# A change to a kernel

A Trainium2 kernel in raw Bass. Each change is traced through the code before it is run; then its result is given, and at the end why.

## The inputs

From the reference program:

~~~python
kernel_name = 'mk_adaln_d2_jaxref_r4_fc2bb1'
~~~

The reference program's inputs, by name, type and shape:

~~~text
L0_attn_x: float32 [4, 1024, 256]
L0_attn_wq_w: float32 [256, 256]
L0_attn_wq_b: float32 [256]
L0_attn_wk_w: float32 [256, 256]
L0_attn_wk_b: float32 [256]
L0_attn_wv_w: float32 [256, 256]
L0_attn_wv_b: float32 [256]
L0_attn_wo_w: float32 [256, 256]
L0_attn_wo_b: float32 [256]
L0_attn_qn_w: float32 [16]
L0_attn_kn_w: float32 [16]
L0_ffn_gate_v: float32 [8, 256]
L0_ffn_gate_g: float32 [8]
L0_ffn_gate_b: float32 [8]
L0_ffn_w1_v: float32 [8, 1024, 256]
L0_ffn_w1_g: float32 [8, 1024]
L0_ffn_b1: float32 [8, 1024]
L0_ffn_w2_v: float32 [8, 256, 1024]
L0_ffn_w2_g: float32 [8, 256]
L0_ffn_b2: float32 [8, 256]
L0_c: float32 [4, 256]
L0_wmod: float32 [256, 1536]
L1_attn_Wqkv: float32 [256, 768]
L1_attn_bqkv: float32 [768]
L1_attn_Wproj: float32 [256, 256]
L1_attn_bproj: float32 [256]
L1_ffn_ln_g: float32 [256]
L1_ffn_ln_b: float32 [256]
L1_ffn_rW: float32 [256, 8]
L1_ffn_rb: float32 [8]
L1_ffn_W1: float32 [8, 256, 512]
L1_ffn_b1: float32 [8, 512]
L1_ffn_W2: float32 [8, 512, 256]
L1_ffn_b2: float32 [8, 256]
L1_c: float32 [4, 256]
L1_wmod: float32 [256, 1536]
~~~

## The kernel

This version passes the check below. Parts that the changes do not touch are left out, as marked.

~~~python
from contextlib import ExitStack
import numpy as np
import concourse.bass as bass
from concourse import mybir
ACT = mybir.ActivationFunctionType
ALU = mybir.AluOpType
AX = mybir.AxisListType
F32 = mybir.dt.float32
BF16 = mybir.dt.bfloat16
F16 = mybir.dt.float16
U32 = mybir.dt.uint32
I32 = mybir.dt.int32
P = 128
B, L, D = 4, 1024, 256
N_TOK = B * L
TILES = N_TOK // P
TPB = L // P
DC = D // P
HEADS, HD = 16, 16
# ... lines 20 to 22 left out
EXPERTS = 8
ROWS = 256
XT = 2 * N_TOK // ROWS + EXPERTS
EPS = 1e-5
NEG = -1e30
SLOTS = 6
KROWS = SLOTS * HD
KAUG = KROWS + 3
QK = 4
HALF = 512
HT = HALF // P
def constants():
# ... lines 35 to 48 left out
    ang = (np.arange(L, dtype=np.float32)[None, :] * inv[(r % HD) // 2][:, None]).astype(np.float32)
# ... lines 50 to 52 left out
class Program:
# ... lines 54 to 56 left out
    def sb(self, ctx, name, shape, dt=F32):
        return ctx.enter_context(self.nc.sbuf_tensor(name, shape, dt))
    def ps(self, ctx, name, shape, dt=F32):
        return ctx.enter_context(self.nc.psum_tensor(name, shape, dt))
    def sem(self, ctx, name):
        handle = ctx.enter_context(self.nc.semaphore(name))
        ctx.callback(lambda: self.nc.gpsimd.sem_clear(handle))
        return handle
# ... lines 65 to 80 left out
    def resident(self, ctx):
        self.x = self.sb(ctx, "x_res", [P, TILES, D])
        self.ident = self.sb(ctx, "ident", [P, P])
# ... lines 84 to 87 left out
        self.mod_col = self.sb(ctx, "mod_col", [P, 2, 12, B])
# ... lines 89 to 91 left out
        self.mod_d = nc.dram_tensor("mod_d", (P, 2, 4, B, D), F32, kind="Internal").ap()
        self.parts_d = nc.dram_tensor("parts_d", (2, 3, QK * P, N_TOK), BF16, kind="Internal").ap()
        self.v_d = nc.dram_tensor("v_d", (2, N_TOK, 2 * D), F32, kind="Internal").ap()
    def setup(self):
        nc, d = self.nc, self.dram
        with ExitStack() as ctx:
            cT = self.sb(ctx, "cT", [P, 2, DC, B])
            sT = self.sb(ctx, "sT", [P, 2, DC, B])
            sgm = self.sb(ctx, "sgm", [P, 2, DC, B])
            sbc = self.sb(ctx, "sbc", [P, 2, DC, B, P])
# ... lines 102 to 104 left out
            mod_row = self.sb(ctx, "mod_row", [P, 2, 4, B, D])
# ... lines 106 to 121 left out
            with nc.Block() as block:
                @block.sync
                def _(sp):
# ... lines 125 to 129 left out
                    sp.dma_start(self.ident[:, :], d["c_ident"]).then_inc(const_in, 16)
# ... lines 131 to 138 left out
                def _(pool):
                    pool.memset(ones[:, :], 1.0).then_inc(ones_set, 1)
                    pool.wait_ge(const_in, 48)
                    pool.tensor_copy(self.ident_bf[:, :], self.ident[:, :]).then_inc(cast, 1)
                    pool.tensor_copy(self.ident_h[:, :], self.ident[:, :]).then_inc(cast, 1)
# ... lines 144 to 150 left out
                def _(dve):
                    dve.wait_ge(sig, 1)
                    nc.vector.tensor_tensor(sT[:, :, :, :], cT[:, :, :, :], sgm[:, :, :, :], ALU.mult).then_inc(silu, 1)
                    dve.wait_ge(silu, 1)
                    dve.wait_ge(ones_set, 1)
                    for l in range(2):
                        for c in range(DC):
                            for b in range(B):
                                nc.vector.tensor_scalar(sbc[:, l, c, b, :], ones[:, :], sT[:, l, c, b:b + 1], None, ALU.mult).then_inc(spread, 1)
                    for l in range(2):
                        dve.wait_ge(col_mm, l + 1)
                        cols = pcol[:, l, 0:12 * B].rearrange("p (m b) -> p m b", b=B)
                        nc.vector.tensor_copy(self.mod_col[:, l, :, :], cols).then_inc(mod_ch, 1)
                        dve.wait_ge(mod_ch, 2 * l + 1)
                        ca = self.mod_col[:, l, :, :].rearrange("p (g six) b -> p g six b", six=6)[:, :, 2:4, :]
                        nc.vector.tensor_scalar(ca, ca, 1.0, None, ALU.add).then_inc(mod_ch, 1)
                    n = 0
                    for l in range(2):
                        for kind in range(4):
                            for bp in range(B // 2):
# ... lines 171 to 173 left out
                                if kind >= 2:
                                    nc.vector.tensor_scalar(dst, src, float(kind - 2), None, ALU.add).then_inc(row_ev, 1)
                                else:
                                    dve.wait_ge(row_ev, n)
                                    m = 4 + 3 * (l * 4 + kind * 2 + bp)
                                    nc.vector.tensor_scalar(gtmp[:, :, :], src, 0.0, 2.0, ALU.is_ge, ALU.mult).then_inc(mod_ch, 1)
                                    dve.wait_ge(mod_ch, m + 1)
                                    nc.vector.tensor_scalar(gtmp[:, :, :], gtmp[:, :, :], -1.0, None, ALU.add).then_inc(mod_ch, 1)
                                    dve.wait_ge(mod_ch, m + 2)
                                    nc.vector.tensor_tensor(dst, gtmp[:, :, :], src, ALU.mult).then_inc(mod_ch, 1)
                                    dve.wait_ge(mod_ch, m + 3)
                                    nc.vector.scalar_tensor_tensor(out=dst, in0=dst, scalar=0.25, in1=gtmp[:, :, :], op0=ALU.max, op1=ALU.mult).then_inc(row_ev, 1)
                                n += 1
                @block.tensor
                def _(pe):
                    pe.wait_ge(silu, 1)
                    for l in range(2):
                        for m in range(12):
                            for c in range(DC):
                                mm = nc.tensor.matmul(pcol[:, l, m * B:(m + 1) * B], wmod[:, l, c, m * P:(m + 1) * P], sT[:, l, c, :],
                                                      start=(c == 0), stop=(c == DC - 1))
                        mm.then_inc(col_mm, 1)
                    pe.wait_ge(spread, 2 * DC * B)
                    n = 0
                    for l in range(2):
                        for kind, at in enumerate((2, 5, 3, 4)):
                            for bp in range(B // 2):
                                if n >= 4:
                                    pe.wait_ge(row_ev, n - 3)
                                for bb in range(2):
                                    for c in range(DC):
                                        mm = nc.tensor.matmul(prow[:, n % 4, bb * D:(bb + 1) * D], sbc[:, l, c, 2 * bp + bb, :],
                                                              wmod[:, l, c, at * D:(at + 1) * D], start=(c == 0), stop=(c == DC - 1))
                                mm.then_inc(row_mm, 1)
                                n += 1
    def project(self, layer):
        nc, d = self.nc, self.dram
        rope = layer == 1
        with ExitStack() as ctx:
# ... lines 213 to 253 stand in the diff
                    with nc.allow_non_contiguous_dma(reason="bias and norm columns"):
                        if rope:
                            sp.dma_start(w[:, :, :], d["L1_attn_Wqkv"].rearrange("(c p) n -> p c n", p=P)).then_inc(w_in, 16)
                            sp.dma_start(bias[:, :], d["L1_attn_bqkv"][0:2 * D].rearrange("(c p) -> p c", p=P)).then_inc(w_in, 16)
                            sp.dma_start(bv[:, :], d["L1_attn_bqkv"][2 * D:3 * D].partition_broadcast(P)).then_inc(w_in, 16)
                            sp.dma_start(cs[:, :, :], d["c_rope"]).then_inc(w_in, 16)
                            sp.dma_start(aux[:, :], d["c_swap"]).then_inc(w_in, 16)
                        else:
                            for j, n in enumerate("qkv"):
                                sp.dma_start(w[:, :, j * D:(j + 1) * D], d[f"L0_attn_w{n}_wT"].rearrange("(c p) n -> p c n", p=P)).then_inc(w_in, 16)
                            for j, n in enumerate("qk"):
                                sp.dma_start(bias[:, 2 * j:2 * j + 2], d[f"L0_attn_w{n}_b"].rearrange("(c p) -> p c", p=P)).then_inc(w_in, 16)
                            sp.dma_start(bv[:, :], d["L0_attn_wv_b"].partition_broadcast(P)).then_inc(w_in, 16)
# ... lines 267 to 414 stand in the diff
            if layer == 0:
                ks = list(range(max(0, i - 1), i + 1))
                for h0 in range(0, HG, 4 // len(ks)):
                    out.append((i, range(h0, h0 + 4 // len(ks)), ks, 0))
            else:
                n = i + 1
                per = 4 if n == 1 else 2 if n == 2 else 1
                for h0 in range(0, HG, per):
                    out.append((i, range(h0, h0 + per), list(range(0, min(n, 4))), 0))
                    if n > 4:
                        out.append((i, range(h0, h0 + per), list(range(4, n)), 1))
        return out
    def exp_units(self, layer):
        out = []
        for c in range(2):
            unit = []
            for j in range(TPB):
                lo, hi = j, (TPB if layer else j + 2)
                lo, hi = max(lo, 4 * c), min(hi, 4 * c + 4)
                if lo < hi:
                    unit.append((j, (lo - 4 * c) * P, (hi - 4 * c) * P))
            out.append(unit)
        return out
    def attend(self, layer):
        nc = self.nc
        with ExitStack() as ctx:
            T = f"a{layer}_"
            SETS = 4
            sb = lambda n, s, t=F32: self.sb(ctx, T + n, s, t)
            sem = lambda n: self.sem(ctx, T + n)
            Ks = [sb(f"Ks{i}", [KAUG, HG, L], BF16) for i in range(SETS)]
            Qs = [sb(f"Qs{i}", [KAUG, HG, L], BF16) for i in range(SETS)]
            V4 = [sb(f"V4{i}", [P, TPB, HG, 2 * HD]) for i in range(SETS)]
            NP = 4
            probs = sb("probs", [P, NP, 2, HALF])
            mx = sb("mx", [P, 2, HG, TPB])
            nm = sb("nm", [P, HG * TPB])
            nmr = sb("nmr", [HG * TPB, P])
            nmp = sb("nmp", [HG * TPB, 3, P], BF16)
            oT = sb("oT", [P, HALF])
# ... lines 455 to 475 left out
            def load(sp, par, b, hg):
                pd = self.parts_d[layer]
                row = lambda base: bass.ds(hg * (HG * HD) + base, HG * HD)
                for dst, base, slots in ((Qs[par], 0, SLOT_Q), (Ks[par], D, SLOT_K)):
                    for s, part in enumerate(slots):
                        src = pd[part, row(base), bass.ds(b * L, L)].rearrange("(g e) n -> e g n", e=HD)
                        sp.dma_start(dst[s * HD:(s + 1) * HD, :, :], src).then_inc(kq_in[par], 16)
                vsrc = self.v_d[layer][bass.ds(b * L, L), bass.ds(hg * (HG * 2 * HD), HG * 2 * HD)].rearrange("(t p) n -> p t n", p=P)
# ... lines 484 to 488 left out
            def pe_max(pe, par, s, u):
                i, hs, ks, part = maxu[u]
# ... lines 491 to 493 left out
                for n, h in enumerate(hs):
                    o = n * cols
                    diag = i in ks
                    mm = nc.tensor.matmul(pmx[:, u % 2, o:o + cols], Qs[par][0:KROWS, h, i * P:(i + 1) * P],
                                          Ks[par][0:KROWS, h, ks[0] * P:ks[0] * P + cols], start=True, stop=not diag, skip_group_check=True)
                    if diag and layer:
                        mm = nc.tensor.matmul(pmx[:, u % 2, o + cols - P:o + cols], self.ident_bf[:, :], mask[:, 0, :], start=False, stop=True, skip_group_check=True)
                    elif diag:
                        mm = nc.tensor.matmul(pmx[:, u % 2, o:o + cols], self.ident_bf[:, :], mask[:, 0, 2 * P - cols:2 * P], start=False, stop=True, skip_group_check=True)
                mm.then_inc(s_done, 1)
            def pe_nmT(pe, s):
                pe.wait_ge(nm_ready, s + 1)
                nc.tensor.transpose(pms[0:HG * TPB, 0:P], nm[:, :], self.ident[:, :]).then_inc(nmT_done, 1)
            def pe_st(pe, par, s, u):
# ... lines 508 to 510 left out
                for hh in range(2):
                    h = 2 * pr + hh
                    out = pst[:, 2 * (u % 2) + hh, :]
                    g0, g1 = c * HALF + q0, c * HALF + q1
                    diag = j * P - c * HALF if layer else q0
                    masked = (0 <= diag) if layer else True
                    mm = nc.tensor.matmul(out[:, q0:q1], Ks[par][:, h, j * P:(j + 1) * P], Qs[par][:, h, g0:g1], start=True, stop=not masked, skip_group_check=True)
                    if masked and layer:
                        mm = nc.tensor.matmul(out[:, diag:diag + P], self.ident_bf[:, :], mask[:, 1, :], start=False, stop=True, skip_group_check=True)
                    elif masked:
                        m0 = g0 - j * P
                        mm = nc.tensor.matmul(out[:, q0:q1], self.ident_bf[:, :], mask[:, 1, m0:m0 + q1 - q0], start=False, stop=True, skip_group_check=True)
                mm.then_inc(st_done, 1)
            def pe_pv(pe, par, s, v):
# ... lines 525 to 528 left out
                for h in range(HG):
                    mm = nc.tensor.matmul(pacc[32 * h:32 * h + 32, q0:q1], V4[par][:, j, h, :], probs[:, (2 * v + h // 2) % NP, h % 2, q0:q1],
                                          start=(k == 0), stop=(k == len(halves[c]) - 1), skip_group_check=True)
                mm.then_inc(pv_done, 1)
            def pe_oT(pe, s, c):
                pe.wait_ge(acc_out, 2 * s + c + 1)
                for t in range(4):
                    tr = nc.tensor.transpose(pms[:, t * P:(t + 1) * P], oT[:, t * P:(t + 1) * P], self.ident[:, :])
                tr.then_inc(oT_done, 1)
            seq = []
            for v in range(NV):
                seq += [("st", 2 * v), ("st", 2 * v + 1)]
                if v:
                    seq.append(("pv", v - 1))
                if v == len(halves[0]) + 1:
                    seq.append(("oT", 0))
            seq.append(("pv", NV - 1))
# ... lines 546 to 556 left out
            def pe_body(pe, par, s, maxes):
                for kind, a in plan:
                    if kind == "st":
                        pe_st(pe, par, s, a)
                    elif kind == "pv":
                        pe_pv(pe, par, s, a)
                    elif kind == "oT":
# ... lines 564 to 567 left out
                    elif maxes and kind == "max":
                        pe_max(pe, (par + 1) % SETS, s + 1, a)
                    elif maxes and kind == "nmT":
                        pe.wait_ge(norm_done, 2 * s + 2)
                        pe_nmT(pe, s + 1)
            def dve_max(dve, s, u):
                i, hs, ks, part = maxu[u]
# ... lines 575 to 577 left out
                nc.vector.tensor_reduce(mx[:, part, hs[0]:hs[0] + len(hs), i], src, AX.X, ALU.max).then_inc(m_done, 1)
# ... lines 579 to 678 left out
    def out_project(self, layer):
        nc, d = self.nc, self.dram
        with ExitStack() as ctx:
# ... lines 682 to 686 left out
            at = sb("at", [P, 2, D])
# ... lines 688 to 690 left out
            ptr = self.ps(ctx, T + "ptr", [P, 2, 512])
            py = self.ps(ctx, T + "py", [P, 2, 512])
            w_in, copied, tr_done, aT_ready, y_done, y_ch, x_done = (sem(n) for n in ("w_in", "copied", "tr_done", "aT_ready", "y_done", "y_ch", "x_done"))
            wname, bname = ("L0_attn_wo_wT", "L0_attn_wo_b") if layer == 0 else ("L1_attn_Wproj", "L1_attn_bproj")
            with nc.Block() as block:
# ... lines 696 to 709 left out
                def _(pe):
                    pe.wait_ge(w_in, 48)
                    with pe.Fori(0, TILES // 2) as r:
                        for par in range(2):
                            t = 2 * r + par
                            pe.wait_ge(copied, t + 1)
                            for c in range(DC):
                                tr = nc.tensor.transpose(ptr[:, par, c * P:(c + 1) * P], at[:, par, c * P:(c + 1) * P], self.ident[:, :])
# ... lines 718 to 720 left out
                            for c in range(DC):
                                mm = nc.tensor.matmul(py[:, par, 0:D], aT[:, par, c, :], wo[:, c, :], start=(c == 0), stop=(c == DC - 1))
                            mm.then_inc(y_done, 1)
                @block.vector
                def _(dve):
                    dve.wait_ge(w_in, 48)
                    dve.sem_inc(x_done, 2)
                    with dve.Fori(0, B) as b:
                        with dve.Fori(0, TPB // 2) as r:
                            for par in range(2):
# ... lines 731 to 737 left out
                                xt = self.x[:, bass.ds(t, 1), :].rearrange("p a d -> p (a d)")
                                nc.vector.tensor_tensor(xt, xt, y[:, par, :], ALU.add).then_inc(x_done, 1)
    def moe(self, layer):
        nc = self.nc
        with ExitStack() as ctx:
# ... lines 743 to 746 left out
            NH = self.NH
# ... lines 748 to 754 left out
            self.slot = self.sb(ctx, T + "slot", [P, 2, TILES], U32)
# ... lines 756 to 768 left out
    def moe_weights(self, layer):
# ... lines 770 to 773 left out
        with ExitStack() as ctx:
# ... lines 775 to 778 left out
            sq = sb("sq", [P, 2048])
# ... lines 780 to 789 left out
            sq1, ss1, sq2, ss2, root, w2_scaled, hi1, lo1, hi2, lo2, ch, gsq, gss, groot, zeroed = (
# ... lines 791 to 793 left out
            with nc.Block() as block:
# ... lines 795 to 845 left out
                def _(pe):
# ... lines 847 to 850 left out
                    for c in range(DC):
                        mm = nc.tensor.matmul(pgs[:, 0:EXPERTS], ones[:, :], sq[:, c * EXPERTS:(c + 1) * EXPERTS], start=(c == 0), stop=(c == DC - 1))
# ... lines 853 to 910 left out
            stats = sb("stats", [P, HT, nc.vector.BN_STATS_DIM])
            mv = sb("mv", [P, HT, 2])
            sd = sb("sd", [P, HT])
            rstd = sb("rstd", [P, HT])
            eps = sb("eps", [P, 1])
# ... lines 916 to 919 left out
            ptr = self.ps(ctx, T + "ptr", [P, 2, 512])
# ... lines 921 to 923 left out
            stats_seen = sem("stats_seen")
# ... lines 925 to 1034 left out
            at = sb("at", [P, TILES])
# ... lines 1036 to 1146 left out
    def moe_tiles(self, layer):
# ... lines 1148 to 1150 left out
        with ExitStack() as ctx:
# ... lines 1152 to 1161 left out
            py = self.ps(ctx, T + "py", [P, 2, 512])
# ... lines 1163 to 1166 left out
            G = NH // 2
# ... lines 1168 to 1343 left out
~~~

## The check

Each version is built for the chip and then run in the instruction-level simulator with its race detector on. The run must end, and the outputs must be finite and agree with the reference within bounds. A version can fail by a data race, a semaphore race, a deadlock, NaN or inf, wrong values, a read of memory that it has not written, or a refusal by the build. The simulator fills memory that was never written with NaN and refuses most reads of bytes that still belong to an earlier tile.

## Change 1, to the kernel above

~~~diff
--- before.py
+++ after.py
@@ -213,41 +213,65 @@
             T = f"p{layer}_"
             sb = lambda n, s, t=F32: self.sb(ctx, T + n, s, t)
             sem = lambda n: self.sem(ctx, T + n)
+            HEADS_CH = P // HD
             w = sb("w", [P, DC, 3 * D])
             bias = sb("bias", [P, QK])
             nw = sb("nw", [P, 2])
             bv = sb("bv", [P, D])
             aux = sb("aux", [P, P])
             cs = sb("cs", [P, 2, L]) if rope else None
-            stats = sb("stats", [P, HT, nc.vector.BN_STATS_DIM])
-            mv = sb("mv", [P, HT, 2])
-            sd = sb("sd", [P, HT])
-            rstd = sb("rstd", [P, HT])
+            stats = sb("stats", [P, 2, nc.vector.BN_STATS_DIM])
+            mv = sb("mv", [P, 4, 2])
+            sd = sb("sd", [P, 4])
+            rstd = sb("rstd", [P, 4])
             eps = sb("eps", [P, 1])
             modb = sb("modb", [P, 2, DC])
-            xn = sb("xn", [P, 2, HT, D])
+            xn = sb("xn", [P, 4, D])
             hT = sb("hT", [P, 2, DC, HALF])
-            u = sb("u", [P, 2, HALF])
-            sq = sb("sq", [P, 2, HALF])
-            rn = sb("rn", [P, 2, HALF])
-            un = sb("un", [P, 2, HALF])
+            raw = sb("raw", [P, 2, HALF]) if not rope else None
+            u = sb("u", [P, 4, HALF])
+            side = sb("side", [P, 2, HALF])
+            rn = sb("rn", [P, 2, HALF]) if rope else sb("rn", [P, 4, HT * HEADS_CH])
+            wide = sb("wide", [P, HALF]) if not rope else None
+            un = sb("un", [P, 4, HALF])
             rem = sb("rem", [P, 2, HALF])
-            part = sb("part", [P, 2, QK, 3, HALF], BF16)
+            part = sb("part", [P, 4, 3, HALF], BF16)
             vt = sb("vt", [P, 2, HT, HEADS, 2 * HD])
             ptr = self.ps(ctx, T + "ptr", [P, 2, 512])
             pqk = self.ps(ctx, T + "pqk", [P, 2, 512])
             pax = self.ps(ctx, T + "pax", [P, 2, 512])
             pv = self.ps(ctx, T + "pv", [P, 2, 512])
-            w_in, vt_set, sd_ready, rstd_ready, rn_ready = (sem(n) for n in ("w_in", "vt_set", "sd_ready", "rstd_ready", "rn_ready"))
-            ln, modc = sem("ln"), sem("modc")
-            xn_ready, tr_done, h_ready, qk_done, v_done = (sem(n) for n in ("xn_ready", "tr_done", "h_ready", "qk_done", "v_done"))
-            u_ready, sq_ready, aux_done, post, un_ready = (sem(n) for n in ("u_ready", "sq_ready", "aux_done", "post", "un_ready"))
-            hi_ready, rem_ready, mid_ready, lo_ready, v_ready = (sem(n) for n in ("hi_ready", "rem_ready", "mid_ready", "lo_ready", "v_ready"))
-            part_out = [sem("part_out0"), sem("part_out1")]
+            w_in, vt_set = sem("w_in"), sem("vt_set")
+            stats_ready, stats_seen, mv_ready, sd_ready, rstd_ready = (sem(n) for n in ("stats_ready", "stats_seen", "mv_ready", "sd_ready", "rstd_ready"))
+            xn_ready, tr_done, mod_ready, h_ready, qk_done, v_done, v_ready = (sem(n) for n in ("xn_ready", "tr_done", "mod_ready", "h_ready", "qk_done", "v_done", "v_ready"))
+            raw_ready, u_ready, side_ready, aux_done, mean_ready, rn_ready = (sem(n) for n in ("raw_ready", "u_ready", "side_ready", "aux_done", "mean_ready", "rn_ready"))
+            rms_ready, wide_ready, spread_done = sem("rms_ready"), sem("wide_ready"), sem("spread_done")
+            un_ready, hi_ready, rem_ready, mid_ready, lo_ready = (sem(n) for n in ("un_ready", "hi_ready", "rem_ready", "mid_ready", "lo_ready"))
+            part_out = [sem(f"part_out{i}") for i in range(4)]
             v_out = [sem("v_out0"), sem("v_out1")]
-            stats_seen = sem("stats_seen")
-            weights = 16 * (9 if not rope else 5)
-            POST = 2 if rope else 3
+            constants_in = 16 * (9 if not rope else 5)
+            UNITS = 2 * QK
+            AHEAD = 6
+            HIGH = 3 if rope else 5
+            LAST = HIGH + 2
+            def unit(b, k, behind):
+                q = k - behind
+                if q < 0:
+                    b, q = b - 1, q + UNITS
+                elif q >= UNITS:
+                    b, q = b + 1, q - UNITS
+                if isinstance(b, int) and not 0 <= b < B:
+                    return None
+                return b, q
+            def run(eng, slot):
+                for k in range(-AHEAD, UNITS):
+                    slot(0, k)
+                with eng.Fori(1, B - 1) as b:
+                    for k in range(UNITS):
+                        slot(b, k)
+                for k in range(UNITS + LAST + 1):
+                    slot(B - 1, k)
+            used = lambda count: not isinstance(count, int) or count > 0
             with nc.Block() as block:
                 @block.sync
                 def _(sp):
@@ -267,148 +291,230 @@
                             sp.dma_start(nw[:, 0:1], d["qn_rep"].rearrange("(p a) -> p a", a=1)).then_inc(w_in, 16)
                             sp.dma_start(nw[:, 1:2], d["kn_rep"].rearrange("(p a) -> p a", a=1)).then_inc(w_in, 16)
                             sp.dma_start(aux[:, :], d["c_heads"]).then_inc(w_in, 16)
-                    for half in range(2):
-                        sp.sem_inc(v_out[half], 16)
-                        sp.sem_inc(part_out[half], 16)
                     pd = self.parts_d[layer].rearrange("s (c p) n -> p c s n", p=P)
                     vd = self.v_d[layer].rearrange("(t p) n -> p t n", p=P)
                     with sp.Fori(0, B) as b:
-                        for half in range(2):
-                            n = 2 * b + half
-                            sp.wait_ge(v_ready, HT * n + HT)
-                            sp.dma_start(vd[:, bass.ds(n * HT, HT), :], vt[:, half, :, :, :].rearrange("p t h e -> p t (h e)")).then_inc(v_out[half], 16)
-                            sp.wait_ge(lo_ready, QK * n + QK)
-                            for ch in range(QK):
-                                sp.dma_start(pd[:, ch, :, bass.ds(n * HALF, HALF)], part[:, half, ch, :, :]).then_inc(part_out[half], 16)
+                        for q in range(UNITS):
+                            n, half = UNITS * b + q, q // QK
+                            sp.wait_ge(lo_ready, n + 1)
+                            sp.dma_start(pd[:, q % QK, :, bass.ds((2 * b + half) * HALF, HALF)], part[:, q % 4, :, :]).then_inc(part_out[q % 4], 16)
+                            if q % QK == QK - 1:
+                                sp.wait_ge(v_ready, n + 1)
+                                sp.dma_start(vd[:, bass.ds((2 * b + half) * HT, HT), :], vt[:, half, :, :, :].rearrange("p t h e -> p t (h e)")).then_inc(v_out[half], 16)
                     for half in range(2):
-                        sp.wait_ge(v_out[half], 16 * B + 16)
-                        sp.wait_ge(part_out[half], 16 * QK * B + 16)
+                        sp.wait_ge(v_out[half], 16 * B)
+                    for i in range(4):
+                        sp.wait_ge(part_out[i], 16 * 2 * B)
                 @block.gpsimd
                 def _(pool):
                     pool.memset(vt[:, :, :, :, HD + 1:2 * HD], 0.0).then_inc(vt_set, 1)
                     pool.memset(vt[:, :, :, :, HD:HD + 1], 1.0).then_inc(vt_set, 1)
                     pool.memset(eps[:, :], EPS).then_inc(vt_set, 1)
+                    pool.wait_ge(w_in, constants_in)
+                    def slot(b, k):
+                        if not rope and (at := unit(b, k, 1)):
+                            n, q = UNITS * at[0] + at[1], at[1]
+                            pool.wait_ge(u_ready, n + 1)
+                            if used(n - 1):
+                                pool.wait_ge(aux_done, n - 1)
+                            nc.gpsimd.tensor_tensor(side[:, q % 2, :], u[:, q % 4, :], u[:, q % 4, :], ALU.mult).then_inc(side_ready, 1)
+                        if rope and (at := unit(b, k, 1)):
+                            n, q = UNITS * at[0] + at[1], at[1]
+                            half = q // QK
+                            pool.wait_ge(u_ready, n + 1)
+                            if used(n - 1):
+                                pool.wait_ge(un_ready, n - 1)
+                            nc.gpsimd.tensor_tensor(side[:, q % 2, :], u[:, q % 4, :], cs[:, 0, half * HALF:(half + 1) * HALF], ALU.mult).then_inc(side_ready, 1)
+                        if at := unit(b, k, LAST):
+                            n, q = UNITS * at[0] + at[1], at[1]
+                            pool.wait_ge(mid_ready, n + 1)
+                            nc.gpsimd.tensor_tensor(part[:, q % 4, 2, :], rem[:, q % 2, :], part[:, q % 4, 1, :], ALU.subtract).then_inc(lo_ready, 1)
+                    run(pool, slot)
                 @block.vector
                 def _(dve):
-                    dve.wait_ge(w_in, weights)
+                    dve.wait_ge(w_in, constants_in)
                     dve.wait_ge(vt_set, 2)
-                    with dve.Fori(0, B) as b:
-                        for half in range(2):
-                            n = 2 * b + half
-                            xt = lambda t: self.x[:, bass.ds(TPB * b + HT * half + t, 1), :].rearrange("p a d -> p (a d)")
-                            K = 2 * HT
-                            for t in range(HT):
-                                nc.vector.bn_stats(stats[:, t, :], xt(t)).then_inc(ln, 1)
-                            dve.wait_ge(ln, K * n + HT)
+                    def slot(b, k):
+                        norm = unit(b, k, -AHEAD)
+                        if norm:
+                            n, q = UNITS * norm[0] + norm[1], norm[1]
+                            nc.vector.bn_stats(stats[:, q % 2, :], self.x[:, bass.ds(n, 1), :].rearrange("p a d -> p (a d)")).then_inc(stats_ready, 1)
+                        if at := unit(b, k, 1):
+                            n, q = UNITS * at[0] + at[1], at[1]
+                            half, t = q // QK, q % QK
+                            dve.wait_ge(v_done, n + 1)
+                            if t == 0 and used(at[0]):
+                                dve.wait_ge(v_out[half], 16 * at[0])
+                            nc.vector.tensor_tensor(vt[:, half, t, :, 0:HD], pv[:, q % 2, 0:D].rearrange("p (h e) -> p h e", e=HD),
+                                                    bv[:, :].rearrange("p (h e) -> p h e", e=HD), ALU.add).then_inc(v_ready, 1)
+                            if not rope:
+                                dve.wait_ge(raw_ready, n + 1)
+                                if used(n - 3):
+                                    dve.wait_ge(un_ready, n - 3)
+                                nc.vector.tensor_scalar(u[:, q % 4, :], raw[:, q % 2, :], 1e4, -1e4, ALU.min, ALU.max).then_inc(u_ready, 1)
+                        if norm:
+                            n, q = UNITS * norm[0] + norm[1], norm[1]
+                            dve.wait_ge(stats_ready, n + 1)
                             dve.sem_inc(stats_seen, 1)
-                            for t in range(HT):
-                                nc.vector.bn_aggr(mv[:, t, :], stats[:, t, :]).then_inc(ln, 1)
-                            dve.wait_ge(ln, K * n + 2 * HT)
+                            nc.vector.bn_aggr(mv[:, q % 4, :], stats[:, q % 2, :]).then_inc(mv_ready, 1)
+                        if not rope and (at := unit(b, k, 5)):
+                            n, q = UNITS * at[0] + at[1], at[1]
+                            ch = q % QK
+                            dve.wait_ge(spread_done, n + 1)
+                            if used(n - 3):
+                                dve.wait_ge(rem_ready, n - 3)
+                            nc.vector.scalar_tensor_tensor(out=un[:, q % 4, :], in0=u[:, q % 4, :], scalar=nw[:, ch // 2:ch // 2 + 1], in1=pax[:, 1, :],
+                                                           op0=ALU.mult, op1=ALU.mult).then_inc(un_ready, 1)
+                        if at := unit(b, k, HIGH + 1):
+                            n, q = UNITS * at[0] + at[1], at[1]
+                            dve.wait_ge(hi_ready, n + 1)
+                            if used(n - 1):
+                                dve.wait_ge(lo_ready, n - 1)
+                            nc.vector.tensor_tensor(rem[:, q % 2, :], un[:, q % 4, :], part[:, q % 4, 0, :], ALU.subtract).then_inc(rem_ready, 1)
+                        if at := unit(b, k, 2):
+                            n, q = UNITS * at[0] + at[1], at[1]
+                            half = q // QK
+                            dve.wait_ge(aux_done, n + 1)
+                            if not rope:
+                                nc.vector.tensor_scalar(rn[:, q % 4, :], pax[:, 0, 0:HT * HEADS_CH], 1.0 / HD, EPS, ALU.mult, ALU.max).then_inc(mean_ready, 1)
+                            else:
+                                nc.vector.tensor_tensor(rn[:, q % 2, :], pax[:, q % 2, :], cs[:, 1, half * HALF:(half + 1) * HALF], ALU.mult).then_inc(mean_ready, 1)
+                        if not rope and (at := unit(b, k, 3)):
+                            n, q = UNITS * at[0] + at[1], at[1]
+                            dve.wait_ge(rms_ready, n + 1)
+                            nc.vector.reciprocal(rn[:, q % 4, :], rn[:, q % 4, :]).then_inc(rn_ready, 1)
+                        if at := unit(b, k, 1 - AHEAD):
+                            n, q = UNITS * at[0] + at[1], at[1]
                             dve.wait_ge(sd_ready, n + 1)
-                            nc.vector.reciprocal(rstd[:, :], sd[:, :]).then_inc(rstd_ready, 1)
+                            nc.vector.reciprocal(rstd[:, q % 4:q % 4 + 1], sd[:, q % 4:q % 4 + 1]).then_inc(rstd_ready, 1)
+                        if rope and (at := unit(b, k, 2)):
+                            n, q = UNITS * at[0] + at[1], at[1]
+                            dve.wait_ge(side_ready, n + 1)
+                            dve.wait_ge(mean_ready, n + 1)
+                            if used(n - 3):
+                                dve.wait_ge(rem_ready, n - 3)
+                            nc.vector.tensor_tensor(un[:, q % 4, :], side[:, q % 2, :], rn[:, q % 2, :], ALU.add).then_inc(un_ready, 1)
+                        if at := unit(b, k, 1 - AHEAD):
+                            n, q = UNITS * at[0] + at[1], at[1]
                             dve.wait_ge(rstd_ready, n + 1)
-                            for t in range(HT):
-                                nc.vector.tensor_scalar(xn[:, half, t, :], xt(t), mv[:, t, 0:1], rstd[:, t:t + 1], ALU.subtract, ALU.mult).then_inc(xn_ready, 1)
-                            for t in range(HT):
-                                dve.wait_ge(v_done, HT * n + t + 1)
-                                if t == 0:
-                                    dve.wait_ge(v_out[half], 16 * b + 16)
-                                nc.vector.tensor_tensor(vt[:, half, t, :, 0:HD], pv[:, t % 2, 0:D].rearrange("p (h e) -> p h e", e=HD),
-                                                        bv[:, :].rearrange("p (h e) -> p h e", e=HD), ALU.add).then_inc(v_ready, 1)
-                                m = QK * n + t
-                                ch, g = t, t % 2
-                                if not rope:
-                                    dve.wait_ge(qk_done, m + 1)
-                                    nc.vector.tensor_scalar(un[:, g, :], pqk[:, g, :], bias[:, ch:ch + 1], 1e4, ALU.add, ALU.min).then_inc(post, 1)
-                                    dve.wait_ge(post, POST * m + 1)
-                                    nc.vector.tensor_scalar(u[:, g, :], un[:, g, :], -1e4, None, ALU.max).then_inc(u_ready, 1)
-                                    dve.wait_ge(aux_done, m + 1)
-                                    nc.vector.tensor_scalar(rn[:, g, :], pax[:, g, :], 1.0 / HD, EPS, ALU.mult, ALU.max).then_inc(post, 1)
-                                    dve.wait_ge(rn_ready, m + 1)
-                                    nc.vector.reciprocal(rn[:, g, :], rn[:, g, :]).then_inc(post, 1)
-                                    dve.wait_ge(post, POST * m + 3)
-                                    nc.vector.scalar_tensor_tensor(out=un[:, g, :], in0=u[:, g, :], scalar=nw[:, ch // 2:ch // 2 + 1], in1=rn[:, g, :],
-                                                                   op0=ALU.mult, op1=ALU.mult).then_inc(un_ready, 1)
-                                else:
-                                    dve.wait_ge(u_ready, m + 1)
-                                    nc.vector.tensor_tensor(sq[:, g, :], u[:, g, :], cs[:, 0, half * HALF:(half + 1) * HALF], ALU.mult).then_inc(post, 1)
-                                    dve.wait_ge(aux_done, m + 1)
-                                    nc.vector.tensor_tensor(rn[:, g, :], pax[:, g, :], cs[:, 1, half * HALF:(half + 1) * HALF], ALU.mult).then_inc(post, 1)
-                                    dve.wait_ge(post, POST * m + 2)
-                                    nc.vector.tensor_tensor(un[:, g, :], sq[:, g, :], rn[:, g, :], ALU.add).then_inc(un_ready, 1)
-                                dve.wait_ge(hi_ready, m + 1)
-                                nc.vector.tensor_tensor(rem[:, g, :], un[:, g, :], part[:, half, ch, 0, :], ALU.subtract).then_inc(rem_ready, 1)
-                                dve.wait_ge(mid_ready, m + 1)
-                                nc.vector.tensor_tensor(part[:, half, ch, 2, :], rem[:, g, :], part[:, half, ch, 1, :], ALU.subtract).then_inc(lo_ready, 1)
+                            if used(n - 3):
+                                dve.wait_ge(tr_done, n - 3)
+                            nc.vector.tensor_scalar(xn[:, q % 4, :], self.x[:, bass.ds(n, 1), :].rearrange("p a d -> p (a d)"), mv[:, q % 4, 0:1], rstd[:, q % 4:q % 4 + 1],
+                                                    ALU.subtract, ALU.mult).then_inc(xn_ready, 1)
+                    run(dve, slot)
                 @block.scalar
                 def _(act):
-                    act.wait_ge(w_in, weights)
+                    act.wait_ge(w_in, constants_in)
                     act.wait_ge(vt_set, 3)
-                    with act.Fori(0, B) as b:
-                        for half in range(2):
-                            n = 2 * b + half
-                            if half == 0:
+                    def slot(b, k):
+                        if not rope and (at := unit(b, k, 4)):
+                            n, q = UNITS * at[0] + at[1], at[1]
+                            act.wait_ge(rn_ready, n + 1)
+                            if used(n):
+                                act.wait_ge(spread_done, n)
+                            nc.scalar.activation(wide[:, :].rearrange("p (g e) -> p g e", e=HD), rn[:, q % 4, :].unsqueeze(2).broadcast_to([P, HT * HEADS_CH, HD]),
+                                                 ACT.Copy).then_inc(wide_ready, 1)
+                        if not rope and (at := unit(b, k, 3)):
+                            n, q = UNITS * at[0] + at[1], at[1]
+                            act.wait_ge(mean_ready, n + 1)
+                            nc.scalar.activation(rn[:, q % 4, :], rn[:, q % 4, :], ACT.Sqrt, bias=eps[:, :]).then_inc(rms_ready, 1)
+                        if at := unit(b, k, 1 - AHEAD):
+                            n, q = UNITS * at[0] + at[1], at[1]
+                            act.wait_ge(mv_ready, n + 1)
+                            nc.scalar.activation(sd[:, q % 4:q % 4 + 1], mv[:, q % 4, 1:2], ACT.Sqrt, bias=eps[:, :]).then_inc(sd_ready, 1)
+                        if at := unit(b, k, 2 - AHEAD):
+                            n, q = UNITS * at[0] + at[1], at[1]
+                            half, t = q // HT, q % HT
+                            if q == 0:
+                                if used(n):
+                                    act.wait_ge(h_ready, n)
                                 for j in range(2):
-                                    nc.scalar.activation(modb[:, j, :], self.mod_col[:, layer, 2 * j:2 * j + 2, bass.ds(b, 1)].rearrange("p c a -> p (c a)"),
-                                                         ACT.Copy).then_inc(modc, 1)
-                                act.wait_ge(modc, 2 * b + 2)
-                            act.wait_ge(ln, 2 * HT * n + 2 * HT)
-                            nc.scalar.activation(sd[:, :], mv[:, :, 1], ACT.Sqrt, bias=eps[:, :]).then_inc(sd_ready, 1)
-                            for t in range(HT):
-                                act.wait_ge(tr_done, HT * n + t + 1)
-                                for c in range(DC):
-                                    a = nc.scalar.activation(hT[:, half, c, t * P:(t + 1) * P], ptr[:, t % 2, c * P:(c + 1) * P], ACT.Identity,
-                                                             bias=modb[:, 0, c:c + 1], scale=modb[:, 1, c:c + 1])
-                                a.then_inc(h_ready, 1)
-                            for ch in range(QK):
-                                m, g = QK * n + ch, ch % 2
-                                if not rope:
-                                    act.wait_ge(u_ready, m + 1)
-                                    nc.scalar.activation(sq[:, g, :], u[:, g, :], ACT.Square).then_inc(sq_ready, 1)
-                                    act.wait_ge(post, POST * m + 2)
-                                    nc.scalar.activation(rn[:, g, :], rn[:, g, :], ACT.Sqrt, bias=eps[:, :]).then_inc(rn_ready, 1)
-                                else:
-                                    act.wait_ge(qk_done, m + 1)
-                                    nc.scalar.activation(u[:, g, :], pqk[:, g, :], ACT.Identity, bias=bias[:, ch:ch + 1]).then_inc(u_ready, 1)
-                                act.wait_ge(un_ready, m + 1)
-                                if ch == 0:
-                                    act.wait_ge(part_out[half], 16 * QK * b + 16)
-                                nc.scalar.activation(part[:, half, ch, 0, :], un[:, g, :], ACT.Copy).then_inc(hi_ready, 1)
-                                act.wait_ge(rem_ready, m + 1)
-                                nc.scalar.activation(part[:, half, ch, 1, :], rem[:, g, :], ACT.Copy).then_inc(mid_ready, 1)
+                                    nc.scalar.activation(modb[:, j, :], self.mod_col[:, layer, 2 * j:2 * j + 2, bass.ds(at[0], 1)].rearrange("p c a -> p (c a)"),
+                                                         ACT.Copy).then_inc(mod_ready, 1)
+                                act.wait_ge(mod_ready, 2 * at[0] + 2)
+                            act.wait_ge(tr_done, n + 1)
+                            for c in range(DC):
+                                a = nc.scalar.activation(hT[:, half, c, t * P:(t + 1) * P], ptr[:, q % 2, c * P:(c + 1) * P], ACT.Identity,
+                                                         bias=modb[:, 0, c:c + 1], scale=modb[:, 1, c:c + 1])
+                            a.then_inc(h_ready, 1)
+                        if at := unit(b, k, 0):
+                            n, q = UNITS * at[0] + at[1], at[1]
+                            ch = q % QK
+                            act.wait_ge(qk_done, n + 1)
+                            if not rope:
+                                if used(n - 1):
+                                    act.wait_ge(u_ready, n - 1)
+                                nc.scalar.activation(raw[:, q % 2, :], pqk[:, q % 2, :], ACT.Identity, bias=bias[:, ch:ch + 1]).then_inc(raw_ready, 1)
+                            else:
+                                if used(n - 3):
+                                    act.wait_ge(un_ready, n - 3)
+                                nc.scalar.activation(u[:, q % 4, :], pqk[:, q % 2, :], ACT.Identity, bias=bias[:, ch:ch + 1]).then_inc(u_ready, 1)
+                        if at := unit(b, k, HIGH):
+                            n, q = UNITS * at[0] + at[1], at[1]
+                            act.wait_ge(un_ready, n + 1)
+                            left = 2 * at[0] + q // 4
+                            if used(left):
+                                act.wait_ge(part_out[q % 4], 16 * left)
+                            nc.scalar.activation(part[:, q % 4, 0, :], un[:, q % 4, :], ACT.Copy).then_inc(hi_ready, 1)
+                        if at := unit(b, k, HIGH + 1):
+                            n, q = UNITS * at[0] + at[1], at[1]
+                            act.wait_ge(rem_ready, n + 1)
+                            nc.scalar.activation(part[:, q % 4, 1, :], rem[:, q % 2, :], ACT.Copy).then_inc(mid_ready, 1)
+                    run(act, slot)
                 @block.tensor
                 def _(pe):
-                    pe.wait_ge(w_in, weights)
-                    with pe.Fori(0, B) as b:
-                        for half in range(2):
-                            n = 2 * b + half
+                    pe.wait_ge(w_in, constants_in)
+                    def slot(b, k):
+                        if at := unit(b, k, 2 - AHEAD):
+                            n, q = UNITS * at[0] + at[1], at[1]
+                            pe.wait_ge(xn_ready, n + 1)
+                            if used(n - 1):
+                                pe.wait_ge(h_ready, n - 1)
+                            for c in range(DC):
+                                tr = nc.tensor.transpose(ptr[:, q % 2, c * P:(c + 1) * P], xn[:, q % 4, c * P:(c + 1) * P], self.ident[:, :])
+                            tr.then_inc(tr_done, 1)
+                        if rope and (at := unit(b, k, 1)):
+                            n, q = UNITS * at[0] + at[1], at[1]
+                            pe.wait_ge(u_ready, n + 1)
+                            if used(n - 1):
+                                pe.wait_ge(mean_ready, n - 1)
+                            nc.tensor.matmul(pax[:, q % 2, :], aux[:, :], u[:, q % 4, :], start=True, stop=True).then_inc(aux_done, 1)
+                        if not rope and (at := unit(b, k, 2)):
+                            n, q = UNITS * at[0] + at[1], at[1]
+                            pe.wait_ge(side_ready, n + 1)
+                            if used(n):
+                                pe.wait_ge(mean_ready, n)
                             for t in range(HT):
-                                pe.wait_ge(xn_ready, HT * n + t + 1)
-                                if t >= 2:
-                                    pe.wait_ge(h_ready, HT * n + t - 1)
-                                for c in range(DC):
-                                    tr = nc.tensor.transpose(ptr[:, t % 2, c * P:(c + 1) * P], xn[:, half, t, c * P:(c + 1) * P], self.ident[:, :])
-                                tr.then_inc(tr_done, 1)
-                            pe.wait_ge(h_ready, HT * n + HT)
+                                mm = nc.tensor.matmul(pax[:, 0, t * HEADS_CH:(t + 1) * HEADS_CH], side[:, q % 2, t * P:(t + 1) * P],
+                                                      aux[:, :].rearrange("p (h e) -> p h e", e=HD)[:, :, 0], start=True, stop=True)
+                            mm.then_inc(aux_done, 1)
+                        if at := unit(b, k, 0):
+                            n, q = UNITS * at[0] + at[1], at[1]
+                            half, ch = q // QK, q % QK
+                            if ch == 0:
+                                pe.wait_ge(h_ready, n + HT)
+                            if used(n - 1):
+                                if rope:
+                                    pe.wait_ge(u_ready, n - 1)
+                                else:
+                                    pe.wait_ge(raw_ready, n - 1)
+                            for c in range(DC):
+                                mm = nc.tensor.matmul(pqk[:, q % 2, :], w[:, c, ch * P:(ch + 1) * P], hT[:, half, c, :], start=(c == 0), stop=(c == DC - 1))
+                            mm.then_inc(qk_done, 1)
+                            if used(n - 1):
+                                pe.wait_ge(v_ready, n - 1)
+                            for c in range(DC):
+                                mm = nc.tensor.matmul(pv[:, q % 2, 0:D], hT[:, half, c, ch * P:(ch + 1) * P], w[:, c, 2 * D:3 * D], start=(c == 0), stop=(c == DC - 1))
+                            mm.then_inc(v_done, 1)
+                        if not rope and (at := unit(b, k, 4)):
+                            n, q = UNITS * at[0] + at[1], at[1]
+                            pe.wait_ge(wide_ready, n + 1)
+                            if used(n):
+                                pe.wait_ge(un_ready, n)
                             for t in range(HT):
-                                ch, g = t, t % 2
-                                m = QK * n + ch
-                                if t >= 2:
-                                    pe.wait_ge(un_ready, m - 1)
-                                for c in range(DC):
-                                    mm = nc.tensor.matmul(pqk[:, g, :], w[:, c, ch * P:(ch + 1) * P], hT[:, half, c, :], start=(c == 0), stop=(c == DC - 1))
-                                mm.then_inc(qk_done, 1)
-                                if t >= 2:
-                                    pe.wait_ge(v_ready, HT * n + t - 1)
-                                for c in range(DC):
-                                    mm = nc.tensor.matmul(pv[:, t % 2, 0:D], hT[:, half, c, t * P:(t + 1) * P], w[:, c, 2 * D:3 * D], start=(c == 0), stop=(c == DC - 1))
-                                mm.then_inc(v_done, 1)
-                                if not rope:
-                                    pe.wait_ge(sq_ready, m + 1)
-                                    nc.tensor.matmul(pax[:, g, :], aux[:, :], sq[:, g, :], start=True, stop=True).then_inc(aux_done, 1)
-                                else:
-                                    pe.wait_ge(u_ready, m + 1)
-                                    nc.tensor.matmul(pax[:, g, :], aux[:, :], u[:, g, :], start=True, stop=True).then_inc(aux_done, 1)
+                                mm = nc.tensor.matmul(pax[:, 1, t * P:(t + 1) * P], wide[:, t * P:(t + 1) * P], self.ident[:, :], start=True, stop=True)
+                            mm.then_inc(spread_done, 1)
+                    run(pe, slot)
     def max_units(self, layer):
         out = []
         for i in range(TPB):
~~~

### Trace

1. The hunks in order.
 - Hunk 1, buffers: `stats` shrinks to 2 slots. `mv`, `sd`, `rstd` and `xn` become 4 slots. `u` and `un` become 4 slots, `sq` becomes `side`, and `raw` and `wide` are new for layer 0. `rn` is [P,4,32] in layer 0 and [P,2,512] in layer 1. `part` becomes [P,4,3,512].
 - Hunk 1, semaphores and helpers: new names, with `part_out` now four. `unit`, `run` and `used` define a skewed pipeline with `UNITS`=8, `AHEAD`=6, `HIGH`=5/3 and `LAST`=7/5 (layer 0/layer 1).
 - Hunk 2, sync: the initial `sem_inc`s go; one part DMA per unit, one v DMA per four units.
 - Hunk 2, gpsimd: gains `side` and the low part.
 - Hunk 2, vector, scalar, tensor: the bodies become `slot` functions. `pax` bank 0 holds the head sums and bank 1 the spread in layer 0.

2. Space. Old work buffers: `xn` 8192, five of 4096, `part` 24576, in all 53248 bytes a partition. New in layer 0: 4096+4096+8192+4096+512+2048+8192+4096+12288 = 47616. SBUF shrinks. PSUM stays four tensors of two banks, eight banks.

3. Does `run` visit each unit once? Prologue b=0 takes k=-6..7, the loop takes b=1,2, the tail takes b=3 with k=0..15 in layer 0. For `bn_stats`, q=k+6: k=-6 gives unit 0, and k=2 of b=0 gives b=1, q=0. In the tail, k=1 gives unit 31 and k=2 gives b=4, so `None`. For the low part, k=14 of the tail gives unit 31. Inside the loop, the smallest wait value comes from `un` at b=1, k=0: unit 3, `n - 3`=0. No negative count arises, and every unit is covered once.

4. Normalisation. `stats[q % 2]` for unit n+2 is rewritten after `dve.wait_ge(sd_ready, n + 1)`, whose producer waited `mv_ready`, so the aggregate of n is done. `xn` waits `tr_done, n - 3`, which covers unit n-4. `mv` slot reuse for n+4 follows DVE's wait for `sd_ready` n+3; ACT reached that `sqrt` after `hT` of n, which waited for the transpose of n and so for `xn` of n. Closed by the sd wait.

5. `hT`: could ACT overwrite a half that PE still reads? Half 0 of b=1 starts at unit 8; its first write waits `tr_done, n + 1`=9. PE issues that transpose in slot 4, after the v matmul of unit 3 in slot 3. The Trainium skill states for TensorE that matmuls complete in program order, so the earlier readers are finished. Closed by that wait.

6. Layer 0 arithmetic. The four `aux` matmuls put tokens on partitions and sum the eight heads into columns t*8+h, if `c_heads` is the head-block matrix its previous use implies; its values are not printed. `wide` repeats each sum 16 times, and the product with `ident` gives partition h*16+e, token column j. The bank has several `start=True` groups at disjoint columns, none accumulating; the skill says `first_mm` clears bits, not data. GpSimd reads only SBUF, and `un` reads one PSUM operand. These are legal.

7. Buffer reuse. `raw` waits `u_ready, n - 1`; `u` waits `un_ready, n - 3`; `side` waits `aux_done, n - 1` (layer 0) or `un_ready, n - 1` (layer 1); `rem` waits `lo_ready, n - 1`; `un` waits `rem_ready, n - 3`; `pax` bank 0 waits `mean_ready, n` and bank 1 `un_ready, n`. In layer 1, `rn[q % 2]` of n is rewritten in slot n+2 after that slot's `rem` of n-2 waited `hi_ready`, hence after `un` of n-2. `part` waits `16 * left`, and `left`=2b+q//4 matches the DMAs earlier issued on that slot. Ordered.

8. Does the main per-slot order cycle, taking layer 0 and leaving the output DMAs aside? In slot k, PE's transpose, aux and qk/v need only results of slot k-1 or older (the aux input comes from Pool's slot k-1). ACT's wide, sqrt and sd need slot k-1. DVE up to `rem` needs slot k-1. DVE's `mean` then needs PE's aux of slot k, ACT's hi needs DVE's `un` of slot k, and PE's spread needs ACT's wide and DVE's `un`. These edges have no cycle.

9. Now the v output wait. DVE writes:
 `if t == 0 and used(at[0]): dve.wait_ge(v_out[half], 16 * at[0])`
 At b=0 it is skipped. Its first use for half 0 is unit 8, at b=1, k=1 (behind 1, q=0): `v_out[0]` >= 16. What raises it? On sync, at b=0, q=3, the sequence is `sp.wait_ge(lo_ready, n + 1)` with n=3, so `lo_ready` >= 4; then the part DMA; then `v_ready` >= 4; then the DMA incrementing `v_out[0]`. So the first 16 needs the low part of unit 3.

10. Who makes `lo_ready` = 4? Pool's subtract for unit 3 waits `mid_ready` >= 4. ACT's mid copy of unit 3 waits `rem_ready` >= 4. DVE issues `rem` at `unit(b, k, HIGH + 1)`, in layer 0 behind 6. Unit 3 needs global slot 9, that is b=1, k=1: q=1-6=-5, turned into b=0, q=3.
 That is the same DVE slot as the wait in step 9. In `slot` the vt block (behind 1) stands before the `rem` block. DVE therefore waits for `v_out[0]` >= 16 before it can issue the `rem` that `v_out[0]` depends on.

11. Could the 16 come otherwise? The old initial `sp.sem_inc(v_out[half], 16)` is removed, and the DMA is the only increment printed. At that point `rem` has run in slots 6, 7 and 8 for units 0, 1, 2, so `rem_ready`=3 and `lo_ready` can reach only 3. Sync sits at `lo_ready` >= 4 ahead of the v DMA, though `v_ready` is already past 4. The circle is DVE vt(8) → v DMA → `lo_ready` 4 → mid(3) → rem(3) → DVE, behind vt(8).

12. Layer 1 check: `HIGH`=3 puts `rem` behind 4, so unit 3 is done in slot 7, before slot 9. Layer 1 does not have this circle; layer 0 does.

13. Weighing. Slots, counts and operands closed in steps 2 to 8. The circle of steps 9 to 11 rests on program order within DVE and sync alone, so it is met on every schedule, in the first trip of the layer 0 loop. The forecast is a hang in layer 0's projection, with DVE waiting on `v_out[0]`.

Verdict before the run: it deadlocks (chance of passing: 3 in 100).

### Result

The version deadlocked.

~~~text
DeadlockException: Deadlock detected!
simulate(): machine quiescent with 23 timeline(s) still parked — deadlock:
  Core 0: DVE waits for an instruction of its own.
  The program has branches, so an instruction said to be still to come may never run.
  Core 0: DVE is stuck at I-756 (TensorScalarPtr, kernel.py:354): p0_un_ready (Sem143) is 0 and must be >= 1. DVE I-761 (TensorScalarPtr, kernel.py:366) would add 1, but comes 3 instructions after this wait, on the same engine; 23 more instructions would add to it.
  Core 0: PL is stuck at I-481 (EventSemaphore, just before kernel.py:320): p0_u_ready (Sem135) is 4 and must be >= 5. DVE I-756 (TensorScalarPtr, kernel.py:354) would add 1, but DVE is stuck at it; 19 more instructions would add to it.
  Core 0: SP is stuck at I-19928 (FusedRegOps, just before kernel.py:300): p0_lo_ready (Sem147) is 0 and must be >= 1. PL 
~~~

## Trying a fix

DVE's I-756 is the layer 0 clamp into `u[:, q % 4, :]`, stuck on `un_ready` >= 1. With `used(n - 3)` that is n=4, in slot 5 (behind 1). The four-slot `u` makes it wait for `un` of unit 0, which is behind 5: slot 5 too, but later in DVE's `slot`. PL's `u_ready` 4 of 5 follows; SP's line is cut. Step 7 took that wait as ordered, and step 8 missed it. The `un` block must precede the clamp; its own inputs come from slot 4.

The circle of steps 9 to 11 lies behind it. Reordering DVE alone cannot cure that: Pool's `side` of unit 8 needs `u_ready` 9 before lo(3). Sync must send each v half before waiting for that half's low parts.

~~~diff
--- before.py
+++ after.py
@@ -297,9 +297,9 @@
                         for q in range(UNITS):
                             n, half = UNITS * b + q, q // QK
+                            if q % QK == 0:
+                                sp.wait_ge(v_ready, n + QK)
+                                sp.dma_start(vd[:, bass.ds((2 * b + half) * HT, HT), :], vt[:, half, :, :, :].rearrange("p t h e -> p t (h e)")).then_inc(v_out[half], 16)
                             sp.wait_ge(lo_ready, n + 1)
                             sp.dma_start(pd[:, q % QK, :, bass.ds((2 * b + half) * HALF, HALF)], part[:, q % 4, :, :]).then_inc(part_out[q % 4], 16)
-                            if q % QK == QK - 1:
-                                sp.wait_ge(v_ready, n + 1)
-                                sp.dma_start(vd[:, bass.ds((2 * b + half) * HT, HT), :], vt[:, half, :, :, :].rearrange("p t h e -> p t (h e)")).then_inc(v_out[half], 16)
                     for half in range(2):
                         sp.wait_ge(v_out[half], 16 * B)
@@ -340,4 +340,12 @@
                             n, q = UNITS * norm[0] + norm[1], norm[1]
                             nc.vector.bn_stats(stats[:, q % 2, :], self.x[:, bass.ds(n, 1), :].rearrange("p a d -> p (a d)")).then_inc(stats_ready, 1)
+                        if not rope and (at := unit(b, k, 5)):
+                            n, q = UNITS * at[0] + at[1], at[1]
+                            ch = q % QK
+                            dve.wait_ge(spread_done, n + 1)
+                            if used(n - 3):
+                                dve.wait_ge(rem_ready, n - 3)
+                            nc.vector.scalar_tensor_tensor(out=un[:, q % 4, :], in0=u[:, q % 4, :], scalar=nw[:, ch // 2:ch // 2 + 1], in1=pax[:, 1, :],
+                                                           op0=ALU.mult, op1=ALU.mult).then_inc(un_ready, 1)
                         if at := unit(b, k, 1):
                             n, q = UNITS * at[0] + at[1], at[1]
@@ -358,12 +366,4 @@
                             dve.sem_inc(stats_seen, 1)
                             nc.vector.bn_aggr(mv[:, q % 4, :], stats[:, q % 2, :]).then_inc(mv_ready, 1)
-                        if not rope and (at := unit(b, k, 5)):
-                            n, q = UNITS * at[0] + at[1], at[1]
-                            ch = q % QK
-                            dve.wait_ge(spread_done, n + 1)
-                            if used(n - 3):
-                                dve.wait_ge(rem_ready, n - 3)
-                            nc.vector.scalar_tensor_tensor(out=un[:, q % 4, :], in0=u[:, q % 4, :], scalar=nw[:, ch // 2:ch // 2 + 1], in1=pax[:, 1, :],
-                                                           op0=ALU.mult, op1=ALU.mult).then_inc(un_ready, 1)
                         if at := unit(b, k, HIGH + 1):
                             n, q = UNITS * at[0] + at[1], at[1]
~~~

In slot k, `un` of k-5 now precedes the clamp of k-1. The v DMA for units 0 to 3 needs only `v_ready` 4, from slot 4, well before vt(8) in slot 9. For the half at units 4 to 7 it also follows lo(3), Pool slot 10, before vt(12) in slot 13. `part` reuse still leaves two slots. Counts and buffers are unchanged. The left risk is a race or wrong layer 0 values that the hang hid, `c_heads` being unprinted. Chance of passing: 85 in 100.

The patched version passed the check.

The run confirms that the two moves together pass; neither was tested alone, and the patched version was not run on a chip. They cure the self-wait. "must precede the clamp" is too strong: more `u` slots would also do, for more SBUF. So is "Sync must send each v half before": ahead of the half's third `lo_ready` wait is enough. Part DMAs 0 and 4 now also wait for the whole v half. "Reordering DVE alone cannot cure that" holds only for moves within a slot: even with the clamp of unit 8 ahead of vt(8), Pool's `side` of unit 9 stands ahead of lo(3) in slot 10 and needs DVE's clamp of slot 10. Moving vt a slot later, after that clamp, was not tried.

## Why change 1 failed

A wait can end only if the increment it needs stands earlier in the same engine's program order or can be reached by another engine. Here unit 4 is the first whose clamp waits, since n-3 was 0 for unit 3, and that wait is needed: units 0 and 4 share `u[:, 0, :]`. Before the change each unit's `un` stood ahead of the next unit's clamp.

A wait for a DMA must not stand ahead of work that sync awaits before issuing it. Earlier, each v DMA came before its half's `lo_ready` wait, and the initial `sem_inc` covered the first write of each half; the first reuse needed the first DMA.

The rule comes from the code's order and from the Trainium skill's PSUM page, where VectorE's queue is strict FIFO. A chip would hang too (not run).

The trace in hindsight. The outcome was reached by a wrong cause. Steps 9 to 11 blame `v_out[0]`, awaited by unit 8 in slot 9; DVE stops at slot 5.

Step 6: "`wide` repeats each sum 16 times" is false: it repeats the reciprocal of each root.

Step 8: "DVE up to `rem` needs slot k-1" is false, since the clamp needs `un` of slot k. "These edges have no cycle" therefore speaks for a list that lacks the edge that closes one.

Step 11: `rem` "has run in slots 6, 7 and 8" and "`rem_ready`=3" are false for this run: DVE issues no `rem`, so 0. "Sync sits at `lo_ready` >= 4" is false too: it waits for 1. Even with the first fault gone, "`lo_ready` can reach only 3" would be 2, since Pool's `side` of unit 8 stands ahead of lo(2) in slot 9.

Step 13: "in the first trip of the layer 0 loop" should be the prologue, "waiting on `v_out[0]`" should be `un_ready`. Its "closed in steps 2 to 8" fails at step 8, and the circle said to be "met on every schedule" is not reached in this run.

The `v_out` circle is a real second fault by the code; no run showed it alone. The patched version lacks it.

To carry over. When a loop is skewed into slots, check each buffer-reuse wait whose producer is on the same engine: at the first slot where the wait is active, the awaited increment must stand earlier in that engine's program order. Then follow waits on DMAs through the issuing queue's own order.
